# Start-up initialisation of the selector and bias-row buffers in a two-layer cross-attention kernel, with its semaphore counts

A Trainium2 kernel in raw Bass, reviewed for correctness before it was run.

## The reference

~~~python
import numpy as np
import jax
import jax.numpy as jnp
def _softmax(x, axis=-1):
    return jax.nn.softmax(x, axis=axis)
def _gelu(x):
    return jax.nn.gelu(x, approximate=True)
def _silu(x):
    return jax.nn.silu(x)
def _sigmoid(x):
    return jax.nn.sigmoid(x)
def _layernorm(x, axis=-1, eps=1e-05):
    m = jnp.mean(x, axis=axis, keepdims=True)
    v = jnp.var(x, axis=axis, keepdims=True)
    return (x - m) / jnp.sqrt(v + eps)
def _scatter_add(tgt, idx, src, axis=0):
    return tgt.at[idx].add(src)
def _segment_sum(src, seg, n):
    return jax.ops.segment_sum(src, seg, n)
kernel_name = 'mk_xattn_seq_d2_seqx_r2_f9e0b3'
def setup_inputs(seed: int=0):
    np.random.seed(seed)
    _w = jnp.asarray
    def _rec_inputs():
        import jax
        import jax.numpy as jnp
        _rk = jax.random.key(seed)
        x = -0.0003929 + 0.9999 * jax.random.normal(jax.random.fold_in(_rk, 1), (64, 256, 512), jnp.float32)
        _lenS = 256 - jax.random.randint(jax.random.fold_in(_rk, 7), (64,), 0, max(1, 256 // 4) + 1, jnp.int32)
        _lenS2 = 256 - jax.random.randint(jax.random.fold_in(_rk, 8), (64,), 0, max(1, 256 // 4) + 1, jnp.int32)
        _ctx_512P = jax.random.normal(jax.random.fold_in(_rk, 11), (64, 16, 256), jnp.float32)
        _ctx_512c = jax.random.dirichlet(jax.random.fold_in(_rk, 511), 0.3 * jnp.ones((16,), jnp.float32), (64, 256))
        _ctx_512t = jnp.einsum('bsk,bkd->bsd', _ctx_512c, _ctx_512P)
        _ctx_512t = _ctx_512t * jax.lax.rsqrt(jnp.mean(jnp.square(_ctx_512t)) + 1e-12) * 0.953939
        ctx_512 = 4.13588e-05 + 0.999923 * (_ctx_512t + 0.3 * jax.random.normal(jax.random.fold_in(_rk, 611), (64, 256, 256), jnp.float32))
        return (x, ctx_512)
    x, ctx_512 = _rec_inputs()
    def _L0_xattn_setup():
        import jax, jax.numpy as jnp
        import numpy as np
        QUERY_DIM = 512
        KEY_DIM = 256
        HIDDEN_DIM = 512
        B, LQ, LK = (8, 1024, 1024)
        key = jax.random.key(seed)
        ks = jax.random.split(key, 10)
        s_q = 1.0 / np.sqrt(QUERY_DIM)
        s_k = 1.0 / np.sqrt(KEY_DIM)
        s_h = 1.0 / np.sqrt(HIDDEN_DIM)
        return {'query': jax.random.normal(ks[0], (B, LQ, QUERY_DIM), jnp.float32), 'key': jax.random.normal(ks[1], (B, LK, KEY_DIM), jnp.float32), 'Wq': jax.random.uniform(ks[2], (QUERY_DIM, HIDDEN_DIM), jnp.float32, -s_q, s_q), 'bq': jax.random.uniform(ks[3], (HIDDEN_DIM,), jnp.float32, -s_q, s_q), 'Wk': jax.random.uniform(ks[4], (KEY_DIM, HIDDEN_DIM), jnp.float32, -s_k, s_k), 'bk': jax.random.uniform(ks[5], (HIDDEN_DIM,), jnp.float32, -s_k, s_k), 'Wv': jax.random.uniform(ks[6], (KEY_DIM, HIDDEN_DIM), jnp.float32, -s_k, s_k), 'bv': jax.random.uniform(ks[7], (HIDDEN_DIM,), jnp.float32, -s_k, s_k), 'Wo': jax.random.uniform(ks[8], (HIDDEN_DIM, QUERY_DIM), jnp.float32, -s_h, s_h), 'bo': jax.random.uniform(ks[9], (QUERY_DIM,), jnp.float32, -s_h, s_h)}
    _L0_xattn_all = _L0_xattn_setup()
    _L0_xattn_in = {k: v for k, v in _L0_xattn_all.items() if k in ('Wq', 'bq', 'Wk', 'bk', 'Wv', 'bv', 'Wo', 'bo')}
    del _L0_xattn_all
    def _L1_xattn_setup():
        import jax, jax.numpy as jnp
        import numpy as np
        B, T, E = (8, 2048, 512)
        M, L = (128, 256)
        EPS = 1e-06
        key = jax.random.key(seed)
        ks = jax.random.split(key, 5)
        return {'emb': jax.random.normal(ks[0], (B, T, E), dtype=jnp.float32), 'latent': jax.random.normal(ks[1], (B, M, L), dtype=jnp.float32), 'Wq': jax.random.normal(ks[2], (E, E), dtype=jnp.float32) * (1.0 / np.sqrt(E)), 'bq': jnp.zeros((E,), dtype=jnp.float32), 'Wk': jax.random.normal(ks[3], (L, E), dtype=jnp.float32) * (1.0 / np.sqrt(L)), 'bk': jnp.zeros((E,), dtype=jnp.float32), 'Wv': jax.random.normal(ks[4], (L, E), dtype=jnp.float32) * (1.0 / np.sqrt(L)), 'bv': jnp.zeros((E,), dtype=jnp.float32), 'gamma': jnp.ones((E,), dtype=jnp.float32), 'beta': jnp.zeros((E,), dtype=jnp.float32)}
    _L1_xattn_all = _L1_xattn_setup()
    _L1_xattn_in = {k: v for k, v in _L1_xattn_all.items() if k in ('Wq', 'bq', 'Wk', 'bk', 'Wv', 'bv', 'gamma', 'beta')}
    del _L1_xattn_all
    return {'x': x, 'ctx_512': ctx_512, 'L0_xattn_Wq': _L0_xattn_in['Wq'], 'L0_xattn_bq': _L0_xattn_in['bq'], 'L0_xattn_Wk': _L0_xattn_in['Wk'], 'L0_xattn_bk': _L0_xattn_in['bk'], 'L0_xattn_Wv': _L0_xattn_in['Wv'], 'L0_xattn_bv': _L0_xattn_in['bv'], 'L0_xattn_Wo': _L0_xattn_in['Wo'], 'L0_xattn_bo': _L0_xattn_in['bo'], 'L1_xattn_Wq': _L1_xattn_in['Wq'], 'L1_xattn_bq': _L1_xattn_in['bq'], 'L1_xattn_Wk': _L1_xattn_in['Wk'], 'L1_xattn_bk': _L1_xattn_in['bk'], 'L1_xattn_Wv': _L1_xattn_in['Wv'], 'L1_xattn_bv': _L1_xattn_in['bv'], 'L1_xattn_gamma': _L1_xattn_in['gamma'], 'L1_xattn_beta': _L1_xattn_in['beta']}
def reference(x, ctx_512, L0_xattn_Wq, L0_xattn_bq, L0_xattn_Wk, L0_xattn_bk, L0_xattn_Wv, L0_xattn_bv, L0_xattn_Wo, L0_xattn_bo, L1_xattn_Wq, L1_xattn_bq, L1_xattn_Wk, L1_xattn_bk, L1_xattn_Wv, L1_xattn_bv, L1_xattn_gamma, L1_xattn_beta):
    import jax
    import jax.numpy as jnp
    def _L0_xattn_ref(query, key, Wq, bq, Wk, bk, Wv, bv, Wo, bo):
        import jax, jax.numpy as jnp
        import numpy as np
        QUERY_DIM = 512
        KEY_DIM = 256
        HIDDEN_DIM = 512
        B, LQ, LK = (8, 1024, 1024)
        scale = HIDDEN_DIM ** (-0.5)
        Q = jnp.einsum('bqd,dh->bqh', query, Wq) + bq
        K = jnp.einsum('bkd,dh->bkh', key, Wk) + bk
        V = jnp.einsum('bkd,dh->bkh', key, Wv) + bv
        scores = jnp.einsum('bqh,bkh->bqk', Q, K) * scale
        weights = jax.nn.softmax(scores, axis=-1)
        attended = jnp.einsum('bqk,bkh->bqh', weights, V)
        out = jnp.einsum('bqh,hd->bqd', attended, Wo) + bo
        return query + out
    def _L1_xattn_ref(emb, latent, Wq, bq, Wk, bk, Wv, bv, gamma, beta):
        import jax, jax.numpy as jnp
        import numpy as np
        B, T, E = (8, 2048, 512)
        M, L = (128, 256)
        EPS = 1e-06
        q = jnp.einsum('bte,ef->btf', emb, Wq) + bq
        k = jnp.einsum('bml,le->bme', latent, Wk) + bk
        v = jnp.einsum('bml,le->bme', latent, Wv) + bv
        scale = 1.0 / jnp.sqrt(jnp.asarray(E, dtype=q.dtype))
        w = jnp.einsum('bte,bme->btm', q, k) * scale
        w = jax.nn.softmax(w, axis=1)
        pred = jnp.einsum('btm,bme->bte', w, v)
        x = pred + emb
        mu = jnp.mean(x, axis=-1, keepdims=True)
        var = jnp.var(x, axis=-1, keepdims=True)
        return (x - mu) * jax.lax.rsqrt(var + EPS) * gamma + beta
    x = _L0_xattn_ref(x, ctx_512, L0_xattn_Wq, L0_xattn_bq, L0_xattn_Wk, L0_xattn_bk, L0_xattn_Wv, L0_xattn_bv, L0_xattn_Wo, L0_xattn_bo)
    x = _L1_xattn_ref(x, ctx_512, L1_xattn_Wq, L1_xattn_bq, L1_xattn_Wk, L1_xattn_bk, L1_xattn_Wv, L1_xattn_bv, L1_xattn_gamma, L1_xattn_beta)
    return x
_drawn_inputs = setup_inputs
def setup_inputs(seed=0):
    import zlib
    import numpy as np
    out = dict(_drawn_inputs(seed))
    spreads = {'L1_xattn_bq': (0.0, 0.8),
     'L1_xattn_bk': (0.0, 0.1),
     'L1_xattn_bv': (0.0, 0.1),
     'L1_xattn_gamma': (1.0, 0.2),
     'L1_xattn_beta': (0.0, 0.1)}
    factors = {'L0_xattn_Wq': 3.03,
     'L0_xattn_bq': 8.0,
     'L0_xattn_Wk': 3.017,
     'L0_xattn_bk': 8.0,
     'L0_xattn_bv': 3.262}
    for name, (base, spread) in spreads.items():
        noise = np.random.default_rng([zlib.crc32(name.encode()), seed]).standard_normal(out[name].shape)
        drawn = base * np.exp(spread * noise) if base else spread * noise
        out[name] = jnp.asarray(drawn.astype(out[name].dtype))
    for name, factor in factors.items():
        out[name] = (out[name] * factor).astype(out[name].dtype)
    return out
~~~

## The kernel before

This version failed with a data race:

~~~text
RaceCondition: Single-core race (core 0)
WRITE(pick) without proper synchronization with prior op WRITE(pick) which is DVE instruction #2, but this WRITE is only synchronized with DVE instructions through #0.
Prior Instruction I-2853 : DVE Memset out=[dt.float32@pick_set:[[128, 128], [1, 128]]] mode=Const constant=0 
Current Instruction I-2854 : DVE Memset out=[dt.float32@pick_set:[[128, 128], [1, 1]]] mode=Const constant=1065353216 
~~~

~~~python
import concourse.bass as bass
from concourse import mybir
from contextlib import ExitStack
P = 128
NSEQ, S, D, L = 64, 256, 512, 256
H = 512
DT, LT, HT, ST = D // P, L // P, H // P, S // P
XW, CW = DT * S, LT * S
SCALE = float(H) ** -0.5
EPS = 1e-6
LOOP_FROM, LOOP_TRIPS = 4, 14
class Seq:
    def __init__(self, k, base=None):
        self.k, self.base = k, base
    def plus(self, d):
        return Seq(self.k + d, self.base)
    def there(self):
        return self.base is not None or 0 <= self.k < NSEQ
    def count(self, each=1, of=0, back=0):
        c = each * (self.k - back) + of + 1
        return c if self.base is None else 4 * each * self.base + c
    def landed(self, buffers, back=0):
        c = 16 * ((self.k - back) // buffers + 1)
        return c if self.base is None else 16 * (4 // buffers) * self.base + c
    def index(self):
        return self.k if self.base is None else 4 * self.base + self.k
def build(nc, x, packed, WqT0, bq0, WkT0, WvT0, bv0, Wo0, bo0, WqT1, WkT1, bk1, Wv1, bv1, gamma, beta, out):
    f32, f32r = mybir.dt.float32, mybir.dt.float32r
    ALU, ACT, AX = mybir.AluOpType, mybir.ActivationFunctionType, mybir.AxisListType
    x_v = x.rearrange("n (p q) d -> n p (q d)", q=ST)
    o_v = out.rearrange("n (p q) d -> n p (q d)", q=ST)
    with ExitStack() as stack:
        def sb(name, shape, dt=f32, where=stack):
            return where.enter_context(nc.sbuf_tensor(name, shape, dt))
        def split(name, shape):
            return [sb(name + "_hi", shape, f32r), sb(name + "_lo", shape, f32r)]
        def sem(name):
            return stack.enter_context(nc.semaphore(name))
        ident = sb("ident", [P, P])
        A0 = split("A0", [P, DT, L])
        Bv = split("Bv", [P, LT, D])
        A1 = split("A1", [P, DT, L])
        V1 = split("V1", [P, LT, D])
        pick = sb("pick", [P, P], f32r)
        bvK = sb("bvK", [P, D], f32r)
        row = sb("row", [P, D])
        row_hi = sb("row_hi", [P, D], f32r)
        less = sb("less", [P, 1])
        c0 = sb("c0", [P, LT])
        g1_b = sb("g1_b", [P, D])
        gamma_b = sb("gamma_b", [P, D])
        beta_b = sb("beta_b", [P, D])
        bcol = sb("bcol", [P, 3, HT])
        half = sb("half", [P, ST])
        WqT0_s = sb("WqT0_s", [P, HT, D])
        WkT0_s = sb("WkT0_s", [P, HT, L])
        WkT1_s = sb("WkT1_s", [P, HT, L])
        Wv1_s = sb("Wv1_s", [P, LT, D])
        with ExitStack() as early:
            WqT1_s = sb("WqT1_s", [P, HT, D], where=early)
            WvT0_s = sb("WvT0_s", [P, HT, L], where=early)
            Wo0_s = sb("Wo0_s", [P, HT, D], where=early)
        Y = [sb(f"Y{n}", [P, ST, D]) for n in range(2)]
        w = [split(f"w{n}", [P, ST, S]) for n in range(2)]
        wcT = split("wcT", [P, LT, S])
        IN = [sb(f"IN{n}", [P, XW + 2 * CW]) for n in range(2)]
        xT = [split(f"xT{n}", [P, DT, S]) for n in range(2)]
        CC = [split(f"CC{n}", [P, 2 * CW]) for n in range(4)]
        R = [sb(f"R{n}", [P, ST, D]) for n in range(4)]
        uT = split("uT", [P, LT, S])
        vT = split("vT", [P, LT, S])
        PT = split("PT", [P, ST, S])
        PcT = split("PcT", [P, LT, S])
        yT = split("yT", [P, DT, S])
        E0 = sb("E0", [P, ST, S])
        dots = [sb(f"dots{n}", [P, D]) for n in range(ST)]
        gcol = [sb(f"gcol{n}", [P, ST]) for n in range(2)]
        gT = [sb(f"gT{n}", [P, 1, S]) for n in range(2)]
        srow = sb("srow", [P, S], f32r)
        nmax0, Z0, rz0 = sb("nmax0", [P, ST]), sb("Z0", [P, ST]), sb("rz0", [P, ST])
        nmax1, Z1, rz1 = sb("nmax1", [P, ST]), sb("Z1", [P, ST]), sb("rz1", [P, ST])
        stats = sb("stats", [P, ST, 6])
        mv = sb("mv", [P, ST, 2])
        ve, nmu, rstd, nmr = (sb(n, [P, ST]) for n in ("ve", "nmu", "rstd", "nmr"))
        bank = [stack.enter_context(nc.psum_tensor(f"bank{n}", [P, 512], f32)) for n in range(8)]
        g_bank = s_bank = bank[0]
        PT_bank = bank[1]
        v_bank = Pc_bank = bank[2]
        u_bank = wc_bank = bank[3]
        S0_bank, S1_bank = bank[4], bank[5]
        out_bank = pred_bank = bank[6:8]
        yT_bank = [bank[1], bank[0]]
        w_in = [sem(f"w_in{n}") for n in range(7)]
        b_in, const_set, pick_set = sem("b_in"), sem("const_set"), sem("pick_set")
        su_full, su_hi, su_lo = sem("su_full"), sem("su_hi"), sem("su_lo")
        in_in = [sem(f"in_in{n}") for n in range(2)]
        x_in = [sem(f"x_in{n}") for n in range(4)]
        y_out = [sem(f"y_out{n}") for n in range(2)]
        xT_hi, xT_lo, CC_hi, CC_lo = sem("xT_hi"), sem("xT_lo"), sem("CC_hi"), sem("CC_lo")
        u_full, u_hi, u_lo = sem("u_full"), sem("u_hi"), sem("u_lo")
        S0_full, nmax0_set, E0_set, rz0_set = sem("S0_full"), sem("nmax0_set"), sem("E0_set"), sem("rz0_set")
        PT_full, PT_hi, PT_lo = sem("PT_full"), sem("PT_hi"), sem("PT_lo")
        Pc_full, Pc_hi, Pc_lo = sem("Pc_full"), sem("Pc_hi"), sem("Pc_lo")
        out_full, x1_set = sem("out_full"), sem("x1_set")
        dot_set, g_set, g_full, gT_set = sem("dot_set"), sem("g_set"), sem("g_full"), sem("gT_set")
        yT_full, yT_hi, yT_lo = sem("yT_full"), sem("yT_hi"), sem("yT_lo")
        v_full, v_hi, v_lo = sem("v_full"), sem("v_hi"), sem("v_lo")
        S1_full, S1_sum, nmax1_set, E1_set = sem("S1_full"), sem("S1_sum"), sem("nmax1_set"), sem("E1_set")
        rz1_set, w_hi, w_lo = sem("rz1_set"), sem("w_hi"), sem("w_lo")
        s_full, s_hi, s_lo = sem("s_full"), sem("s_hi"), sem("s_lo")
        wc_full, wc_hi, wc_lo = sem("wc_full"), sem("wc_hi"), sem("wc_lo")
        pred_full, x2_set = sem("pred_full"), sem("x2_set")
        stats_set, mv_step, mv_set = sem("stats_set"), sem("mv_step"), sem("mv_set")
        norm_step, norm_set = sem("norm_step"), sem("norm_set")
        Y_set, Y_mul, Y_done = sem("Y_set"), sem("Y_mul"), sem("Y_done")
        def fp(ap):
            return ap.bitcast(f32)
        def flat(t):
            return t[:, :, :].rearrange("p a b -> p (a b)")
        def cT(n, a):
            return CC[n.k % 4][a][:, 0:CW].rearrange("p (t k) -> p t k", t=LT)
        def C(n, a):
            return CC[n.k % 4][a][:, CW:2 * CW].rearrange("p (q l) -> p q l", q=ST)
        def first(engine, semaphore, value):
            if not isinstance(value, int) or value > 0:
                engine.wait_ge(semaphore, value)
        block = stack.enter_context(nc.Block())
        @block.sync
        def _(sp):
            def weights(dst, src, n):
                sp.dma_start(dst[:, :, :], src).then_inc(w_in[n], 16)
            def load_IN(n):
                if not n.there():
                    return
                first(sp, xT_lo, n.count(back=2))
                first(sp, CC_lo, n.count(back=2))
                sp.dma_start(IN[n.k % 2][:, :], packed[n.index()]).then_inc(in_in[n.k % 2], 16)
            def load_x(n):
                if not n.there():
                    return
                first(sp, Y_set, n.count(2, 1, back=4))
                sp.dma_start(flat(R[n.k % 4]), x_v[n.index()]).then_inc(x_in[n.k % 4], 16)
            def store(n):
                if not n.there():
                    return
                sp.wait_ge(Y_done, n.count())
                sp.dma_start(o_v[n.index()], flat(Y[n.k % 2])).then_inc(y_out[n.k % 2], 16)
            weights(WqT0_s, WqT0, 0)
            weights(WkT0_s, WkT0, 1)
            load_IN(Seq(0))
            weights(WvT0_s, WvT0, 2)
            weights(Wo0_s, Wo0, 3)
            load_IN(Seq(1))
            weights(WqT1_s, WqT1, 4)
            weights(WkT1_s, WkT1, 5)
            load_x(Seq(0))
            load_x(Seq(1))
            weights(Wv1_s, Wv1, 6)
            load_IN(Seq(2))
            load_x(Seq(2))
            load_IN(Seq(3))
            load_x(Seq(3))
            def body(r):
                load_IN(r.plus(4))
                load_x(r.plus(2))
                store(r.plus(-2))
            load_IN(Seq(4))
            load_IN(Seq(5))
            for r in range(2, LOOP_FROM):
                body(Seq(r))
            with sp.Fori(0, LOOP_TRIPS) as j:
                for k in range(4):
                    body(Seq(LOOP_FROM + k, j))
            for r in range(LOOP_FROM + 4 * LOOP_TRIPS, NSEQ + 2):
                body(Seq(r))
            sp.wait_ge(y_out[0], 16 * (NSEQ // 2))
            sp.wait_ge(y_out[1], 16 * (NSEQ // 2))
        @block.tensor
        def _(pe):
            def product(dst, stat, mov, k, first=True):
                for t in range(k):
                    for n, (a, b) in enumerate(((0, 0), (0, 1), (1, 0))):
                        last = nc.tensor.matmul(dst, stat(a, t), mov(b, t), start=(first and t == 0 and n == 0),
                                                stop=(t == k - 1 and n == 2))
                return last
            def transposes(dst, src):
                for n, s in enumerate(src):
                    last = nc.tensor.transpose(dst[:, n * P:(n + 1) * P], s, ident[:, :])
                return last
            def cols(bank, t):
                return bank[:, t * S:(t + 1) * S]
            def u_(n, l):
                if not n.there():
                    return
                if l == 0:
                    pe.wait_ge(xT_lo, n.count())
                    if n.base is None and n.k < 4:
                        first(pe, u_lo, n.count(2, 1, back=1))
                    else:
                        pe.wait_ge(wc_lo, n.count(back=4))
                last = product(cols(u_bank, l), lambda a, t: A0[a][:, t, l * P:(l + 1) * P],
                               lambda b, t: xT[n.k % 2][b][:, t, :], DT)
                if l == LT - 1:
                    last.then_inc(u_full, 1)
            def S0_(n):
                if not n.there():
                    return
                pe.wait_ge(u_lo, n.count(2, 1))
                pe.wait_ge(CC_lo, n.count())
                first(pe, E0_set, n.count(back=1))
                for q in range(ST):
                    last = product(cols(S0_bank, q), lambda a, t: uT[a][:, t, q * P:(q + 1) * P],
                                   lambda b, t: cT(n, b)[:, t, :], LT)
                last.then_inc(S0_full, 1)
            def PT_(n):
                if not n.there():
                    return
                pe.wait_ge(E0_set, n.count())
                transposes(PT_bank, [E0[:, q, k * P:(k + 1) * P] for k in range(ST) for q in range(ST)]
                           ).then_inc(PT_full, 1)
            def Pc_(n):
                if not n.there():
                    return
                pe.wait_ge(PT_lo, n.count())
                for l in range(LT):
                    last = product(cols(Pc_bank, l), lambda a, t: C(n, a)[:, t, l * P:(l + 1) * P],
                                   lambda b, t: PT[b][:, t, :], ST)
                last.then_inc(Pc_full, 1)
            def out_(n, q):
                if not n.there():
                    return
                if q == 0:
                    pe.wait_ge(Pc_lo, n.count())
                first(pe, x2_set, n.count(2, q, back=3))
                product(out_bank[q][:, :], lambda a, t: PcT[a][:, t, q * P:(q + 1) * P],
                        lambda b, t: Bv[b][:, t, :], LT).then_inc(out_full, 1)
            def yT_(n, h):
                if not n.there():
                    return
                if h == 0:
                    pe.wait_ge(x1_set, n.count(2, 1))
                elif n.base is None and n.k == 1:
                    pe.wait_ge(gT_set, 1)
                transposes(yT_bank[h], [R[n.k % 4][:, q, d * P:(d + 1) * P]
                                        for d in (2 * h, 2 * h + 1) for q in range(ST)]).then_inc(yT_full, 1)
            def v_(n):
                if not n.there():
                    return
                pe.wait_ge(yT_lo, n.count(2, 1))
                for l in range(LT):
                    last = product(cols(v_bank, l), lambda a, t: A1[a][:, t, l * P:(l + 1) * P],
                                   lambda b, t: yT[b][:, t, :], DT)
                last.then_inc(v_full, 1)
            def g_(n):
                if not n.there():
                    return
                pe.wait_ge(g_set, n.count(2, 1))
                transposes(g_bank, [gcol[n.k % 2][:, q:q + 1].to_broadcast([P, P]) for q in range(ST)]
                           ).then_inc(g_full, 1)
            def S1_(n):
                if not n.there():
                    return
                pe.wait_ge(v_lo, n.count())
                first(pe, w_lo, n.count(back=1))
                for m in range(ST):
                    last = product(cols(S1_bank, m), lambda a, t: cT(n, a)[:, t, m * P:(m + 1) * P],
                                   lambda b, t: vT[b][:, t, :], LT)
                last.then_inc(S1_full, 1)
            def s_(n):
                if not n.there():
                    return
                pe.wait_ge(w_lo, n.count())
                if n.plus(1).there():
                    pe.wait_ge(gT_set, n.plus(1).count())
                for t in range(ST):
                    for b in range(2):
                        last = nc.tensor.matmul(s_bank[:, 0:S], pick[:, :], w[n.k % 2][b][:, t, :],
                                                start=(t == 0 and b == 0), stop=(t == ST - 1 and b == 1))
                last.then_inc(s_full, 1)
            def wc_(n):
                if not n.there():
                    return
                if n.plus(3).there():
                    pe.wait_ge(u_lo, n.plus(3).count(2, 1))
                for l in range(LT):
                    last = product(cols(wc_bank, l), lambda a, t: C(n, a)[:, t, l * P:(l + 1) * P],
                                   lambda b, t: w[n.k % 2][b][:, t, :], ST)
                last.then_inc(wc_full, 1)
            def pred_(n, q):
                if not n.there():
                    return
                if q == 0:
                    pe.wait_ge(s_lo, n.count())
                    pe.wait_ge(wc_lo, n.count())
                if n.plus(2).there():
                    pe.wait_ge(x1_set, n.plus(2).count(2, q))
                else:
                    pe.wait_ge(x2_set, n.count(2, q, back=1))
                dst = pred_bank[q][:, :]
                nc.tensor.matmul(dst, srow[:, q * P:(q + 1) * P], bvK[:, :], start=True, stop=False)
                product(dst, lambda a, t: wcT[a][:, t, q * P:(q + 1) * P], lambda b, t: V1[b][:, t, :], LT,
                        first=False).then_inc(pred_full, 1)
            def A_half(dst, WqT, WkT, n):
                for k in (0, 1):
                    d = 2 * n + k
                    for h in range(HT):
                        last = nc.tensor.matmul(dst[:, k * L:(k + 1) * L], WqT[:, h, d * P:(d + 1) * P],
                                                WkT[:, h, :], start=(h == 0), stop=(h == HT - 1))
                last.then_inc(su_full, 1)
            def over_h(dst, stat, mov):
                for h in range(HT):
                    last = nc.tensor.matmul(dst, stat(h), mov[:, h, :], start=(h == 0), stop=(h == HT - 1))
                last.then_inc(su_full, 1)
            def wide(n):
                return lambda h: bcol[:, n, h:h + 1].to_broadcast([P, P])
            pe.wait_ge(w_in[0], 16)
            pe.wait_ge(w_in[1], 16)
            A_half(bank[6], WqT0_s, WkT0_s, 0)
            A_half(bank[7], WqT0_s, WkT0_s, 1)
            pe.wait_ge(b_in, 16 * 7)
            for l in range(LT):
                for h in range(HT):
                    last = nc.tensor.matmul(bank[0][:, l:l + 1], WkT0_s[:, h, l * P:(l + 1) * P],
                                            bcol[:, 0, h:h + 1], start=(h == 0), stop=(h == HT - 1))
            last.then_inc(su_full, 1)
            pe.wait_ge(su_lo, 2)
            u_(Seq(0), 0)
            u_(Seq(0), 1)
            pe.wait_ge(w_in[2], 16)
            pe.wait_ge(w_in[3], 16)
            over_h(bank[5][:, :], lambda h: WvT0_s[:, h, 0:P], Wo0_s)
            S0_(Seq(0))
            over_h(bank[0][:, :], lambda h: WvT0_s[:, h, P:2 * P], Wo0_s)
            u_(Seq(1), 0)
            pe.wait_ge(const_set, 2)
            PT_(Seq(0))
            u_(Seq(1), 1)
            pe.wait_ge(w_in[4], 16)
            pe.wait_ge(w_in[5], 16)
            A_half(bank[6], WqT1_s, WkT1_s, 0)
            Pc_(Seq(0))
            A_half(bank[7], WqT1_s, WkT1_s, 1)
            pe.wait_ge(su_lo, 5)
            over_h(bank[5][:, :], wide(2), WqT1_s)
            over_h(bank[0][:, :], wide(1), Wo0_s)
            pe.wait_ge(su_lo, 7)
            out_(Seq(0), 0)
            out_(Seq(0), 1)
            pe.wait_ge(su_lo, 10)
            yT_(Seq(0), 0)
            yT_(Seq(0), 1)
            def body(r):
                S0_(r.plus(1))
                v_(r)
                g_(r)
                u_(r.plus(2), 0)
                PT_(r.plus(1))
                u_(r.plus(2), 1)
                S1_(r)
                Pc_(r.plus(1))
                s_(r.plus(-1))
                wc_(r.plus(-1))
                out_(r.plus(1), 0)
                out_(r.plus(1), 1)
                pred_(r.plus(-1), 0)
                yT_(r.plus(1), 0)
                yT_(r.plus(1), 1)
                pred_(r.plus(-1), 1)
            for r in range(0, LOOP_FROM):
                if r == 1:
                    pe.wait_ge(pick_set, 1)
                    pe.wait_ge(su_lo, 11)
                body(Seq(r))
            with pe.Fori(0, LOOP_TRIPS) as j:
                for k in range(4):
                    body(Seq(LOOP_FROM + k, j))
            for r in range(LOOP_FROM + 4 * LOOP_TRIPS, NSEQ + 1):
                body(Seq(r))
        @block.scalar
        def _(act):
            def copy(dst, src, **kw):
                return nc.scalar.activation(dst, src, ACT.Copy, **kw)
            for n, v in enumerate((bq0, bv0, bk1)):
                act.dma_start(bcol[:, n, :], v.rearrange("(p t) -> p t", p=P)).then_inc(b_in, 16)
            for dst, v in ((row[0:96, :], bv1), (row[96:P, :], bo0), (gamma_b[:, :], gamma), (beta_b[:, :], beta)):
                act.dma_start(dst, v.rearrange("(a n) -> a n", a=1).to_broadcast([dst.shape[0], D])
                              ).then_inc(b_in, 16)
            def split_hi(n):
                if not n.there():
                    return
                act.wait_ge(in_in[n.k % 2], n.landed(2))
                first(act, u_full, n.count(back=2))
                copy(flat(xT[n.k % 2][0]), IN[n.k % 2][:, 0:XW]).then_inc(xT_hi, 1)
                first(act, wc_full, n.count(back=4))
                copy(CC[n.k % 4][0][:, :], IN[n.k % 2][:, XW:XW + 2 * CW]).then_inc(CC_hi, 1)
            def u_h(n):
                if not n.there():
                    return
                act.wait_ge(u_full, n.count())
                for l in range(LT):
                    nc.scalar.activation(uT[0][:, l, :], u_bank[:, l * S:(l + 1) * S], ACT.Identity,
                                         bias=c0[:, l:l + 1]).then_inc(u_hi, 1)
            def exps0(n):
                if not n.there():
                    return
                act.wait_ge(nmax0_set, n.count())
                for q in range(ST):
                    last = nc.scalar.activation(E0[:, q, :], S0_bank[:, q * S:(q + 1) * S], ACT.Exp,
                                                bias=nmax0[:, q:q + 1], accum_out=Z0[:, q:q + 1])
                last.then_inc(E0_set, 1)
            def PT_h(n):
                if not n.there():
                    return
                act.wait_ge(PT_full, n.count())
                copy(flat(PT[0]), PT_bank[:, :]).then_inc(PT_hi, 1)
            def Pc_h(n):
                if not n.there():
                    return
                act.wait_ge(Pc_full, n.count())
                copy(flat(PcT[0]), Pc_bank[:, :]).then_inc(Pc_hi, 1)
            def yT_h(n, h):
                if not n.there():
                    return
                act.wait_ge(yT_full, n.count(2, h))
                copy(yT[0][:, 2 * h:2 * h + 2, :].rearrange("p a b -> p (a b)"), yT_bank[h][:, :]
                     ).then_inc(yT_hi, 1)
            def sums(n, q):
                if not n.there():
                    return
                act.wait_ge(dot_set, n.count(2, q))
                copy(dots[q][:, :], dots[q][:, :], accum_out=gcol[n.k % 2][:, q:q + 1]).then_inc(g_set, 1)
            def v_h(n):
                if not n.there():
                    return
                act.wait_ge(v_full, n.count())
                copy(flat(vT[0]), v_bank[:, :]).then_inc(v_hi, 1)
            def gT_(n):
                if not n.there():
                    return
                act.wait_ge(g_full, n.count())
                copy(gT[n.k % 2][:, 0, :], g_bank[:, 0:S]).then_inc(gT_set, 1)
            def exps1(n, m):
                if not n.there():
                    return
                if m == 0:
                    act.wait_ge(nmax1_set, n.count())
                E1 = S1_bank[:, m * S:(m + 1) * S]
                nc.scalar.activation(E1, E1, ACT.Exp, bias=nmax1[:, m:m + 1], accum_out=Z1[:, m:m + 1]
                                     ).then_inc(E1_set, 1)
            def w_h(n):
                if not n.there():
                    return
                act.wait_ge(rz1_set, n.count())
                for m in range(ST):
                    copy(w[n.k % 2][0][:, m, :], S1_bank[:, m * S:(m + 1) * S], scale=rz1[:, m:m + 1]
                         ).then_inc(w_hi, 1)
            def s_h(n):
                if not n.there():
                    return
                act.wait_ge(s_full, n.count())
                copy(srow[0:96, :], s_bank[0:96, 0:S]).then_inc(s_hi, 1)
            def wc_h(n):
                if not n.there():
                    return
                act.wait_ge(wc_full, n.count())
                copy(flat(wcT[0]), wc_bank[:, :]).then_inc(wc_hi, 1)
            def normalise(n, q):
                if not n.there():
                    return
                if q == 0:
                    act.wait_ge(norm_set, n.count())
                    first(act, y_out[n.k % 2], n.landed(2, back=2))
                nc.scalar.activation(Y[n.k % 2][:, q, :], R[n.k % 4][:, q, :], ACT.Identity,
                                     bias=nmr[:, q:q + 1], scale=rstd[:, q:q + 1]).then_inc(Y_set, 1)
            def half_hi(dst, n, src, full):
                act.wait_ge(su_full, full)
                copy(dst[:, 2 * n:2 * n + 2, :].rearrange("p a b -> p (a b)"), src[:, :], scale=SCALE
                     ).then_inc(su_hi, 1)
            def Bv_hi(l, src, full):
                act.wait_ge(su_full, full)
                copy(Bv[0][:, l, :], src[:, :]).then_inc(su_hi, 1)
            split_hi(Seq(0))
            half_hi(A0[0], 0, bank[6], 1)
            half_hi(A0[0], 1, bank[7], 2)
            split_hi(Seq(1))
            act.wait_ge(su_lo, 3)
            u_h(Seq(0))
            Bv_hi(0, bank[5], 4)
            exps0(Seq(0))
            Bv_hi(1, bank[0], 5)
            PT_h(Seq(0))
            u_h(Seq(1))
            half_hi(A1[0], 0, bank[6], 6)
            Pc_h(Seq(0))
            half_hi(A1[0], 1, bank[7], 7)
            act.wait_ge(w_in[6], 16)
            copy(flat(V1[0]), flat(Wv1_s)).then_inc(su_hi, 1)
            act.wait_ge(su_lo, 10)
            copy(row_hi[:, :], row[:, :]).then_inc(su_hi, 1)
            split_hi(Seq(2))
            yT_h(Seq(0), 0)
            yT_h(Seq(0), 1)
            sums(Seq(0), 0)
            sums(Seq(0), 1)
            def body(r):
                exps0(r.plus(1))
                v_h(r)
                gT_(r)
                normalise(r.plus(-2), 0)
                PT_h(r.plus(1))
                normalise(r.plus(-2), 1)
                u_h(r.plus(2))
                exps1(r, 0)
                Pc_h(r.plus(1))
                exps1(r, 1)
                s_h(r.plus(-1))
                wc_h(r.plus(-1))
                w_h(r)
                split_hi(r.plus(3))
                yT_h(r.plus(1), 0)
                yT_h(r.plus(1), 1)
                sums(r.plus(1), 0)
                sums(r.plus(1), 1)
            for r in range(0, LOOP_FROM):
                body(Seq(r))
            with act.Fori(0, LOOP_TRIPS) as j:
                for k in range(4):
                    body(Seq(LOOP_FROM + k, j))
            for r in range(LOOP_FROM + 4 * LOOP_TRIPS, NSEQ + 2):
                body(Seq(r))
        @block.vector
        def _(dve):
            def minus(dst, src, hi):
                return nc.vector.tensor_tensor(dst, src, fp(hi), ALU.subtract)
            def u_l(n):
                if not n.there():
                    return
                for l in range(LT):
                    dve.wait_ge(u_hi, n.count(2, l))
                    nc.vector.scalar_tensor_tensor(uT[1][:, l, :], u_bank[:, l * S:(l + 1) * S], c0[:, l:l + 1],
                                                   fp(uT[0][:, l, :]), ALU.add, ALU.subtract).then_inc(u_lo, 1)
            def max0(n):
                if not n.there():
                    return
                dve.wait_ge(S0_full, n.count())
                nc.vector.tensor_reduce(nmax0[:, :], S0_bank[:, :].rearrange("p (a b) -> p a b", a=ST), AX.X,
                                        ALU.max, negate=True).then_inc(nmax0_set, 1)
            def rz0_(n):
                if not n.there():
                    return
                dve.wait_ge(E0_set, n.count())
                nc.vector.reciprocal(rz0[:, :], Z0[:, :]).then_inc(rz0_set, 1)
            def PT_l(n):
                if not n.there():
                    return
                dve.wait_ge(PT_hi, n.count())
                minus(flat(PT[1]), PT_bank[:, :], flat(PT[0])).then_inc(PT_lo, 1)
            def Pc_l(n):
                if not n.there():
                    return
                dve.wait_ge(Pc_hi, n.count())
                minus(flat(PcT[1]), Pc_bank[:, :], flat(PcT[0])).then_inc(Pc_lo, 1)
            def x1(n, q):
                if not n.there():
                    return
                if q == 0:
                    dve.wait_ge(x_in[n.k % 4], n.landed(4))
                    dve.wait_ge(rz0_set, n.count())
                dve.wait_ge(out_full, n.count(2, q))
                nc.vector.scalar_tensor_tensor(R[n.k % 4][:, q, :], out_bank[q][:, :], rz0[:, q:q + 1],
                                               R[n.k % 4][:, q, :], ALU.mult, ALU.add).then_inc(x1_set, 1)
            def yT_l(n, h):
                if not n.there():
                    return
                dve.wait_ge(yT_hi, n.count(2, h))
                lo, hi = (yT[a][:, 2 * h:2 * h + 2, :].rearrange("p a b -> p (a b)") for a in (1, 0))
                minus(lo, yT_bank[h][:, :], hi).then_inc(yT_lo, 1)
            def v_l(n):
                if not n.there():
                    return
                dve.wait_ge(v_hi, n.count())
                minus(flat(vT[1]), v_bank[:, :], flat(vT[0])).then_inc(v_lo, 1)
            def max1(n):
                if not n.there():
                    return
                dve.wait_ge(gT_set, n.count())
                dve.wait_ge(S1_full, n.count())
                E1 = S1_bank[:, :].rearrange("p (a b) -> p a b", a=ST)
                nc.vector.tensor_tensor(E1, E1, gT[n.k % 2][:, :, :].to_broadcast([P, ST, S]), ALU.add
                                        ).then_inc(S1_sum, 1)
                dve.wait_ge(S1_sum, n.count())
                nc.vector.tensor_reduce(nmax1[:, :], E1, AX.X, ALU.max, negate=True).then_inc(nmax1_set, 1)
            def rz1_(n):
                if not n.there():
                    return
                dve.wait_ge(E1_set, n.count(2, 1))
                nc.vector.reciprocal(rz1[:, :], Z1[:, :]).then_inc(rz1_set, 1)
            def w_l(n):
                if not n.there():
                    return
                for m in range(ST):
                    dve.wait_ge(w_hi, n.count(2, m))
                    last = nc.vector.scalar_tensor_tensor(w[n.k % 2][1][:, m, :], S1_bank[:, m * S:(m + 1) * S],
                                                          rz1[:, m:m + 1], fp(w[n.k % 2][0][:, m, :]),
                                                          ALU.mult, ALU.subtract)
                last.then_inc(w_lo, 1)
            def s_l(n):
                if not n.there():
                    return
                dve.wait_ge(s_hi, n.count())
                minus(srow[32:33, :], s_bank[32:33, 0:S], srow[32:33, :]).then_inc(s_lo, 1)
            def wc_l(n):
                if not n.there():
                    return
                dve.wait_ge(wc_hi, n.count())
                minus(flat(wcT[1]), wc_bank[:, :], flat(wcT[0])).then_inc(wc_lo, 1)
            def x2(n, q):
                if not n.there():
                    return
                dve.wait_ge(pred_full, n.count(2, q))
                nc.vector.tensor_tensor(R[n.k % 4][:, q, :], pred_bank[q][:, :], R[n.k % 4][:, q, :], ALU.add
                                        ).then_inc(x2_set, 1)
                dve.wait_ge(x2_set, n.count(2, q))
                nc.vector.bn_stats(stats[:, q, :], R[n.k % 4][:, q, :]).then_inc(stats_set, 1)
            def stats_ready(n):
                if n.there():
                    dve.wait_ge(stats_set, n.count(2, 1))
            def variances(n):
                if not n.there():
                    return
                for q in range(ST):
                    last = nc.vector.bn_aggr(mv[:, q, :], stats[:, q, :])
                last.then_inc(mv_step, 1)
                dve.wait_ge(mv_step, n.count())
                first(dve, norm_set, n.count(back=1))
                nc.vector.tensor_scalar(ve[:, :], mv[:, :, 1], EPS, None, ALU.add)
                nc.vector.tensor_scalar(nmu[:, :], mv[:, :, 0], -1.0, None, ALU.mult).then_inc(mv_set, 1)
            def half_lo(dst, hi, n, src, step):
                dve.wait_ge(su_hi, step)
                nc.vector.scalar_tensor_tensor(dst[:, 2 * n:2 * n + 2, :].rearrange("p a b -> p (a b)"),
                                               src[:, :], SCALE,
                                               fp(hi[:, 2 * n:2 * n + 2, :].rearrange("p a b -> p (a b)")),
                                               ALU.mult, ALU.subtract).then_inc(su_lo, 1)
            def Bv_lo(l, src, step):
                dve.wait_ge(su_hi, step)
                minus(Bv[1][:, l, :], src[:, :], Bv[0][:, l, :]).then_inc(su_lo, 1)
            nc.vector.memset(half[:, :], -0.5)
            nc.vector.memset(fp(pick[:, :]), 0.0)
            for c in (0, 32, 64):
                nc.vector.memset(fp(pick[:, c:c + 1]), 1.0)
            nc.vector.memset(fp(srow[96:P, :]), 0.0)
            nc.vector.memset(fp(srow[96:98, :]), 1.0).then_inc(pick_set, 1)
            half_lo(A0[1], A0[0], 0, bank[6], 1)
            half_lo(A0[1], A0[0], 1, bank[7], 2)
            dve.wait_ge(su_full, 3)
            nc.vector.tensor_scalar(c0[:, :], bank[0][:, 0:LT], SCALE, None, ALU.mult).then_inc(su_lo, 1)
            dve.wait_ge(su_lo, 3)
            u_l(Seq(0))
            Bv_lo(0, bank[5], 3)
            max0(Seq(0))
            Bv_lo(1, bank[0], 4)
            rz0_(Seq(0))
            PT_l(Seq(0))
            u_l(Seq(1))
            half_lo(A1[1], A1[0], 0, bank[6], 5)
            Pc_l(Seq(0))
            half_lo(A1[1], A1[0], 1, bank[7], 6)
            dve.wait_ge(su_hi, 7)
            minus(flat(V1[1]), flat(Wv1_s), flat(V1[0])).then_inc(su_lo, 1)
            dve.wait_ge(su_full, 8)
            nc.vector.tensor_scalar(g1_b[:, :], bank[5][:, :], SCALE, None, ALU.mult).then_inc(su_lo, 1)
            dve.wait_ge(su_full, 9)
            dve.wait_ge(b_in, 16 * 7)
            nc.vector.tensor_tensor(row[96:P, :], bank[0][96:P, :], row[96:P, :], ALU.add).then_inc(su_lo, 1)
            dve.wait_ge(su_hi, 8)
            dve.wait_ge(const_set, 5)
            nc.vector.scalar_tensor_tensor(bvK[:, :], fp(row_hi[:, :]), less[:, 0:1], row[:, :], ALU.mult, ALU.add
                                           ).then_inc(su_lo, 1)
            x1(Seq(0), 0)
            x1(Seq(0), 1)
            yT_l(Seq(0), 0)
            yT_l(Seq(0), 1)
            def body(r):
                x2(r.plus(-2), 1)
                stats_ready(r.plus(-2))
                max0(r.plus(1))
                variances(r.plus(-2))
                rz0_(r.plus(1))
                v_l(r)
                PT_l(r.plus(1))
                u_l(r.plus(2))
                max1(r)
                Pc_l(r.plus(1))
                rz1_(r)
                s_l(r.plus(-1))
                wc_l(r.plus(-1))
                x1(r.plus(1), 0)
                x1(r.plus(1), 1)
                w_l(r)
                x2(r.plus(-1), 0)
                yT_l(r.plus(1), 0)
                yT_l(r.plus(1), 1)
            for r in range(0, LOOP_FROM):
                body(Seq(r))
            with dve.Fori(0, LOOP_TRIPS) as j:
                for k in range(4):
                    body(Seq(LOOP_FROM + k, j))
            for r in range(LOOP_FROM + 4 * LOOP_TRIPS, NSEQ + 2):
                body(Seq(r))
        @block.gpsimd
        def _(pool):
            def split_lo(n):
                if not n.there():
                    return
                raw = IN[n.k % 2]
                pool.wait_ge(xT_hi, n.count())
                nc.gpsimd.tensor_tensor(flat(xT[n.k % 2][1]), raw[:, 0:XW], fp(flat(xT[n.k % 2][0])), ALU.subtract
                                        ).then_inc(xT_lo, 1)
                pool.wait_ge(CC_hi, n.count())
                nc.gpsimd.tensor_tensor(CC[n.k % 4][1][:, :], raw[:, XW:XW + 2 * CW], fp(CC[n.k % 4][0][:, :]),
                                        ALU.subtract).then_inc(CC_lo, 1)
            def dot(n, q):
                if not n.there():
                    return
                pool.wait_ge(x1_set, n.count(2, q))
                first(pool, g_set, n.count(2, q, back=1))
                nc.gpsimd.tensor_tensor(dots[q][:, :], R[n.k % 4][:, q, :], g1_b[:, :], ALU.mult
                                        ).then_inc(dot_set, 1)
            def scales(n):
                if not n.there():
                    return
                pool.wait_ge(mv_set, n.count())
                nc.gpsimd.tensor_tensor(rstd[:, :], ve[:, :], half[:, :], ALU.pow).then_inc(norm_step, 1)
                pool.wait_ge(norm_step, n.count())
                nc.gpsimd.tensor_tensor(nmr[:, :], nmu[:, :], rstd[:, :], ALU.mult).then_inc(norm_set, 1)
            def finish(n):
                if not n.there():
                    return
                y = Y[n.k % 2]
                for q in range(ST):
                    pool.wait_ge(Y_set, n.count(2, q))
                    nc.gpsimd.tensor_tensor(y[:, q, :], y[:, q, :], gamma_b[:, :], ALU.mult).then_inc(Y_mul, 1)
                for q in range(ST):
                    pool.wait_ge(Y_mul, n.count(2, q))
                    last = nc.gpsimd.tensor_tensor(y[:, q, :], y[:, q, :], beta_b[:, :], ALU.add)
                last.then_inc(Y_done, 1)
            nc.gpsimd.memset(ident[:, :], 0.0).then_inc(const_set, 1)
            pool.wait_ge(const_set, 1)
            nc.gpsimd.affine_select(out=ident[:, :], in_=ident[:, :], compare_op=ALU.not_equal, fill=1.0,
                                    base=0, pattern=[[-1, P]], channel_multiplier=1).then_inc(const_set, 1)
            nc.gpsimd.memset(less[:, :], 0.0).then_inc(const_set, 1)
            for n, p in enumerate((64, 97)):
                pool.wait_ge(const_set, 3 + n)
                nc.gpsimd.affine_select(out=less[:, :], in_=less[:, :], compare_op=ALU.not_equal, fill=-1.0,
                                        base=-p, pattern=[[0, 1]], channel_multiplier=1).then_inc(const_set, 1)
            split_lo(Seq(0))
            split_lo(Seq(1))
            pool.wait_ge(su_lo, 9)
            dot(Seq(0), 0)
            dot(Seq(0), 1)
            split_lo(Seq(2))
            pool.wait_ge(b_in, 16 * 7)
            def body(r):
                scales(r.plus(-2))
                finish(r.plus(-2))
                dot(r.plus(1), 0)
                dot(r.plus(1), 1)
                split_lo(r.plus(3))
            for r in range(0, LOOP_FROM):
                body(Seq(r))
            with pool.Fori(0, LOOP_TRIPS) as j:
                for k in range(4):
                    body(Seq(LOOP_FROM + k, j))
            for r in range(LOOP_FROM + 4 * LOOP_TRIPS, NSEQ + 2):
                body(Seq(r))
def kernel(**inputs):
    import numpy as _np
    import concourse.bacc as _bacc
    from concourse import mybir as _mybir
    from concourse.bass_utils import run_bass_kernel_spmd as _run
    a = {k: _np.asarray(v) for k, v in inputs.items()}
    x, c = a["x"], a["ctx_512"]
    xT = x.reshape(NSEQ, P, ST, DT, P).transpose(0, 4, 3, 2, 1).reshape(NSEQ, P, XW)
    cT = c.reshape(NSEQ, P, ST, LT, P).transpose(0, 4, 3, 2, 1).reshape(NSEQ, P, CW)
    arrays = {
        "x": x,
        "packed": _np.concatenate([xT, cT, c.reshape(NSEQ, P, CW)], axis=2),
        "WqT0": a["L0_xattn_Wq"].T.reshape(P, HT, D),
        "bq0": a["L0_xattn_bq"],
        "WkT0": a["L0_xattn_Wk"].T.reshape(P, HT, L),
        "WvT0": a["L0_xattn_Wv"].T.reshape(P, HT, L),
        "bv0": a["L0_xattn_bv"],
        "Wo0": a["L0_xattn_Wo"].reshape(P, HT, D),
        "bo0": a["L0_xattn_bo"],
        "WqT1": a["L1_xattn_Wq"].T.reshape(P, HT, D),
        "WkT1": a["L1_xattn_Wk"].T.reshape(P, HT, L),
        "bk1": a["L1_xattn_bk"],
        "Wv1": a["L1_xattn_Wv"].reshape(LT, P, D).transpose(1, 0, 2),
        "bv1": a["L1_xattn_bv"],
        "gamma": a["L1_xattn_gamma"],
        "beta": a["L1_xattn_beta"],
    }
    arrays = {f"in_{k}": _np.ascontiguousarray(v) for k, v in arrays.items()}
    nc = _bacc.Bacc("TRN2", target_bir_lowering=False, num_devices=1)
    args = [nc.dram_tensor(k, v.shape, _mybir.dt.from_np(v.dtype), kind="ExternalInput").ap()
            for k, v in arrays.items()]
    args.append(nc.dram_tensor("out", (NSEQ, S, D), _mybir.dt.float32, kind="ExternalOutput").ap())
    build(nc, *args)
    r = _run(nc, [arrays], core_ids=[0])
    return r.results[0]["out"]
~~~

## The change

The kernel runs two cross-attention layers and a layer norm over 64 sequences, with hand-written semaphores and hi/lo float32r products. The edit orders the Vector engine's start-up memsets: `pick` and the tail of `srow` are zeroed first, and the second zeroing raises `pick_set`. The engine then waits on that semaphore before it overwrites parts of both buffers with ones. A second increment marks the constants complete, and the Tensor engine now waits for 2 before its first use.

~~~diff
--- before.py
+++ after.py
@@ -367,9 +367,9 @@
                 yT_(r.plus(1), 1)
                 pred_(r.plus(-1), 1)
             for r in range(0, LOOP_FROM):
                 if r == 1:
-                    pe.wait_ge(pick_set, 1)
+                    pe.wait_ge(pick_set, 2)
                     pe.wait_ge(su_lo, 11)
                 body(Seq(r))
             with pe.Fori(0, LOOP_TRIPS) as j:
                 for k in range(4):
@@ -645,11 +645,12 @@
                 dve.wait_ge(su_hi, step)
                 minus(Bv[1][:, l, :], src[:, :], Bv[0][:, l, :]).then_inc(su_lo, 1)
             nc.vector.memset(half[:, :], -0.5)
             nc.vector.memset(fp(pick[:, :]), 0.0)
+            nc.vector.memset(fp(srow[96:P, :]), 0.0).then_inc(pick_set, 1)
+            dve.wait_ge(pick_set, 1)
             for c in (0, 32, 64):
                 nc.vector.memset(fp(pick[:, c:c + 1]), 1.0)
-            nc.vector.memset(fp(srow[96:P, :]), 0.0)
             nc.vector.memset(fp(srow[96:98, :]), 1.0).then_inc(pick_set, 1)
             half_lo(A0[1], A0[0], 0, bank[6], 1)
             half_lo(A0[1], A0[0], 1, bank[7], 2)
             dve.wait_ge(su_full, 3)
~~~

## The check

The check is the build for the chip, then a run in the instruction-level simulator with its race detector on. The run must end, and the outputs must be finite and agree with the reference within bounds. The ways it can end:

A. it passes
B. a data race: two accesses to the same memory (SBUF, PSUM or DRAM) that nothing orders, a PSUM bank conflict among them
C. a semaphore race: a wait that different increments can meet, or an increment or clear that is not ordered with a wait and can change what the wait sees
D. deadlock or hang: instructions wait on each other for ever, whether the build finds the cycle, the simulator stops, or the run times out
E. NaN or inf turns up in an output or on the way
F. wrong values: finite, but they differ from the reference by more than the check allows
G. a read of memory that was never written or still holds another tile's data, or an access out of bounds
H. the build refuses the kernel: no space, an operand or instruction that the hardware rules do not allow, or a check of the builder such as low-precision accumulation
I. the chip stops the program with an error

## The review, before the run

**Start-up memsets (the edited region).** DVE order is now `half`, `pick`=0, `srow[96:P]`=0 with `.then_inc(pick_set, 1)`, then `dve.wait_ge(pick_set, 1)`.
- The earlier race was the column memset overlapping the whole-`pick` memset. The increment sits on the instruction after it, and DVE completes in order, so the wait covers both zeroings.
- Columns 0, 32 and 64 are disjoint, so those three writes need no order among themselves.
- `srow[96:98]`=1 overlaps only `srow[96:P]`=0, which the same wait covers.
- `pick_set` has one incrementing engine and ends at 2. PE waits for 2 at `r == 1`, before `s_(0)` and `pred_(0)`, the first readers. A wait left at 1 would not by itself have covered the ones.

**`srow` in the loop.** `s_h(n)` writes rows 0–95 after `s_full(n)`. PE issues `s_(n)` after `pred_(n-1, 1)`, so the old contents have been read. `s_l` rewrites row 32 after `s_hi`, and `pred_` waits for `s_lo`. Rows 96–127 are written only at start-up. All 128 rows are initialised.

**Bias arithmetic.**
- `less` is −1 at partitions 64 and 97, so `bvK` holds bv hi, hi, lo at rows 0, 32, 64 and the layer-0 bias hi, lo at rows 96, 97.
- `srow` holds s hi, lo, hi, 1, 1 at those rows and zero elsewhere. The sum is s·bv1 + bv0·Wo0 + bo0.
- Leaving the layer-0 bias out of `x1` is valid. Layer 1's softmax runs over t, and that bias shifts every t of one key alike.
- `g1_b` restores the bk1 term, which does depend on t.

**Set-up counts.** `su_full` reaches 9, `su_hi` 8, `su_lo` 11, `const_set` 5 and `b_in` 112. Each wait matches its producer's position. DVE reads `row` for `bvK` after `su_hi` 8, which ACT raises only after `su_lo` 10.

**PSUM reuse.**
- Bank 0: `g_` follows `yT_lo`; `s_` waits for `gT_set(n+1)`; `yT_(r+1, 1)` follows `pred_`'s wait on `s_lo`. Trip 0 has no `s_`, and the special `gT_set` 1 wait covers it.
- Bank 1: `PT_` follows `v_`'s `yT_lo` wait; `yT_` follows `PT_lo`.
- Bank 2: `v_` follows `Pc_lo`; `Pc_` follows `v_lo`.
- Bank 3: `u_(n)` waits for `wc_lo(n-4)`, and `wc_(n)` waits for `u_lo(n+3)`. For n < 4 the previous `u_lo` serves.
- Bank 4: `S0_` waits for the previous `E0_set`. Bank 5: `S1_` waits for the previous `w_lo`.
- Banks 6 and 7: `out_` waits for `x2_set` three back, and `pred_` waits for `x1_set(n+2)`, or the previous `x2_set` for the last two sequences.

**Least trusted place.** `u_h`/`u_l` and `w_h`/`w_l` hand over per half. DVE can read one half of bank 3 or bank 5 while ACT reads the other. The Trainium skill's "PSUM — Partial Sum Buffer" page says ScalarE and VectorE reads of one bank and quadrant collide on silicon. No write is involved and the columns differ, so a race detector should see no unordered conflicting pair. A read-read bank check would fail here.

**SBUF reuse.** `load_IN(n)` waits for both lo splits of n−2. `load_x(n)` waits for both `Y_set` of n−4, which follow every other reader of that `R`. `normalise` waits for the store of n−2. `Y`, `w` and `wcT` overlay 20 KiB of early weights whose last reads precede them through PE order.

**Loop counts.** `count` and `landed` advance by four sequences per trip of `j`, and buffer indices use `k`, unchanged modulo 4. The loop covers r = 4..59, so `plus(4)` reaches 63. Tails run to 64 on PE and 65 elsewhere, which drains sequence 63.

**Deadlock.** Following one trip across all engines, each wait is met by an earlier point of that trip or the trip before. The new self-wait follows its own increment.

**Numerics and build.** Products keep three hi/lo terms, exponentials subtract the row maximum, and variance has EPS. The edit adds no new kind of instruction, and the previous version got as far as the simulator.

Chances: A 83%, B 7%, C 1%, D 2%, E 1%, F 3%, G 1%, H 1%, I 1%.

Forecast: A

## The result

The version failed with a data race.

~~~text
PsumBankConflict: PSUM bank conflict (core 0): DVE READ(bank3) and the earlier Activation READ(bank3) both use PSUM bank 3, partitions 0-31, and nothing orders them: the earlier instruction is Activation instruction #15 and engine DVE is only synchronized with Activation instructions through #14. Two engines may not access one 2048-byte PSUM bank within the same 32-partition quadrant at the same time, reads included and whether or not their bytes overlap (here partitions 0-127 on Activation and 0-127 on DVE): the bank is one single-ported RAM per partition and the hardware does not arbitrate. On trn2 the NEFF runs to completion and NRT reports TRAINIUM_NC_ERROR_TYPE_PSUM_COLLISION (NRT_EXEC_COMPLETED_WITH_ERR, code 1004), a colliding read can return corrupted data and a colliding Activation or DVE write is mostly dropped; measured for every pairing of a PE write, an Activation read or write and a DVE read or write in one block, clean across quadrants and across banks. Order the two with a semaphore wait, or put them on different banks. (neuron-cc's scheduler fences such pairs, in a pass concourse does not run; Tile serializes the accesses to each PSUM bank.)
Prior Instruction I-2307 : ACT Activation out=[dt.float32r@uT_hi_set+256:[[512, 128], [1, 256]]] in=[dt.float32@bank3_set+256:[[512, 128], [1, 256]], dt.float32@c0_set+1:[[2, 128], [1, 1]], 1, 0] func=ActivationFunctionType.Identity  update:S[u_hi]++1
Current Instruction I-2868 : DVE TensorScalarPtr wait:S[u_hi]>=1 out=[dt.float32r@uT_lo_set:[[512, 128], [1, 256]]] in=[dt.float32@bank3_set:[[512, 128], [1, 256]], dt.float32@c0_set:[[2, 128], [1, 1]], dt.float32@uT_hi_set:[[512, 128], [1, 256]]] op0=AluOpType.add reverse0=False op1=AluOpType.subtract reverse1=False apply_transpose=False is_tensor_scalar_addr=False is_scalar_tensor_tensor=True is_tensor_tensor_scan=False negate_second_output=False  update:S[u_lo]++1
~~~

## The repair

A later version passed the same check. Against the failing version:

~~~diff
--- before.py
+++ after.py
@@ -535,8 +535,8 @@
             def u_l(n):
                 if not n.there():
                     return
+                dve.wait_ge(u_hi, n.count(2, 1))
                 for l in range(LT):
-                    dve.wait_ge(u_hi, n.count(2, l))
                     nc.vector.scalar_tensor_tensor(uT[1][:, l, :], u_bank[:, l * S:(l + 1) * S], c0[:, l:l + 1],
                                                    fp(uT[0][:, l, :]), ALU.add, ALU.subtract).then_inc(u_lo, 1)
             def max0(n):
@@ -598,8 +598,8 @@
             def w_l(n):
                 if not n.there():
                     return
+                dve.wait_ge(w_hi, n.count(2, 1))
                 for m in range(ST):
-                    dve.wait_ge(w_hi, n.count(2, m))
                     last = nc.vector.scalar_tensor_tensor(w[n.k % 2][1][:, m, :], S1_bank[:, m * S:(m + 1) * S],
                                                           rz1[:, m:m + 1], fp(w[n.k % 2][0][:, m, :]),
                                                           ALU.mult, ALU.subtract)
~~~

## Which parts matter

Each of these was run through the same check:

- only the part of the repair at lines 538 to 539 (from `for l in range(LT):`) of the failing version: failed with a data race, as before
- only the part of the repair at lines 601 to 602 (from `for m in range(ST):`) of the failing version: failed with a data race, as before

## Why

**The fault.** Two helpers hand a PSUM bank from the Scalar engine to the Vector engine half by half, although both halves lie in the same bank.

`u_h` reads `u_bank[:, l * S:(l + 1) * S]` for l = 0 and 1, and each activation does `.then_inc(u_hi, 1)`. `u_l` waits inside its own loop with `dve.wait_ge(u_hi, n.count(2, l))`, then reads the same half. `u_bank` is `bank[3]`, declared `[P, 512]` in f32. That is 2048 bytes per partition, which is exactly one bank, so the two column ranges 0–255 and 256–511 share it.

**The order of events.** For `Seq(0)`, `count(2, 0)` is 2·0 + 0 + 1 = 1, which is the `wait:S[u_hi]>=1` in the message. This is the start-up call `u_l(Seq(0))`, because only there is the count 1.

1. ACT reads half 0 and raises `u_hi` to 1.
2. ACT goes on to half 1, the read of `bank3_set+256` reported as Activation instruction #15.
3. DVE is released by the 1 and reads `bank3_set` at offset 0.

DVE has been ordered after ACT only through #14. Nothing orders step 3 against step 2. Both cover partitions 0–127, so they meet in every quadrant of bank 3. The detector counts two engines' reads as a conflict when they share a bank and a quadrant and nothing orders them.

**The second place.** `w_h` and `w_l` have the same shape on `S1_bank`, which is `bank[5]`. ACT raises `w_hi` per half, and DVE waits with `dve.wait_ge(w_hi, n.count(2, m))` inside the loop.

**The repair.** Each wait moves in front of its loop and asks for the second increment: `dve.wait_ge(u_hi, n.count(2, 1))` and `dve.wait_ge(w_hi, n.count(2, 1))`. DVE then starts only after both ACT reads have completed. This is a real ordering, so it cures the conflict rather than hiding it. The price is that DVE no longer overlaps ACT's second half. No new cycle arises, because ACT needs nothing from DVE between its two halves.

Both edits are needed: with only one of them, whichever it is, the check still fails with a data race. The messages of those two runs are not printed. By the code, bank 3 should remain when only the `w_l` part is applied, and bank 5 when only the `u_l` part is.

The other half-wise handovers do not have this shape. `yT_h`/`yT_l` use `bank[1]` and `bank[0]`. `half_hi`/`half_lo` use `bank[6]` and `bank[7]`. `Bv_hi`/`Bv_lo` use `bank[5]` and `bank[0]`. This agrees with the repaired version passing.

**What has nothing to do with it.** The reordered memsets and the `pick_set` counts are untouched by the repair, and the repaired version passes with them. The lines of `u_l` and `w_l` are the same in the version before the change, where the run stopped earlier, at the `pick` memsets. The change removed that first report and exposed this one.

## On a chip

Yes, harm is to be expected. The Trainium skill's "PSUM — Partial Sum Buffer" page reports that overlapping ScalarE and VectorE reads of one bank and quadrant raise `PSUM_COLLISION` (status 1004) even at disjoint columns, and that colliding reads mostly return wrong data. This kernel was not run on a chip; whether the two reads overlap in time there depends on timing, but nothing in the code prevents it.

## The review in hindsight

The review found the cause and chose another letter. It named `u_h`/`u_l` and `w_h`/`w_l`, the two pairs that the repair changes, called them the least trusted place, and said that reads of one bank and quadrant collide on silicon.

The step that went wrong is: "No write is involved and the columns differ, so a race detector should see no unordered conflicting pair." It took the detector to work by overlapping bytes and by reads against writes, with nothing to support that. The review then left B at 7%, although it had written that "A read-read bank check would fail here."

The code, the skill page and the wording of ending B, which counts a PSUM bank conflict, had everything needed. `u_bank` is a single `[P, 512]` f32 tensor, so both halves are one 2 KiB bank. The wait for `n.count(2, 0)` is met after the first ACT half, with the second still to run. The skill page it relied on states the hazard by bank and quadrant, reads included, so disjoint columns could not close the suspicion. The rest of its PSUM list ordered one use of a bank after another but did not ask which two engines are inside a bank during one use.

Its reading of the edited memsets agrees with the result, since the printed report names neither buffer and the repaired version passes with them.

## What to carry to other kernels

Check PSUM by bank and 32-partition quadrant, not by bytes: two engines that only read different columns of one bank in the same quadrant still need an order between them. When a producer signals per slice and the consumer waits per slice, ask whether the slices share a bank; if they do, wait for the last slice before the first read. When a change clears one race report, look again at the code that runs after it, because a run that stopped early has not vouched for that code.
